# A change to a kernel

A Trainium2 kernel in raw Bass. Each change is traced through the code before it is run; then its result is given, and at the end why.

## The inputs

From the reference program:

~~~python
kernel_name = 'mk_early_fusion_d1_tok_img2048_r4_8fb439'
~~~

The reference program's inputs, by name, type and shape:

~~~text
x: float32 [8, 256, 64, 2]
txt: float32 [8, 77, 512]
L0_tok_log_dt: float32 [256]
L0_tok_B_ri: float32 [256, 64, 2]
L0_tok_inv_A_real: float32 [256, 64]
L0_tok_A_imag: float32 [256, 64]
L0_attn_w_qkv: float32 [512, 1536]
L0_attn_w_out: float32 [512, 512]
L0_attn_decay_param: float32 [16]
L0_ffn_w1: float32 [2048, 512]
L0_ffn_b1: float32 [2048]
L0_ffn_gamma: float32 [2048]
L0_ffn_beta: float32 [2048]
L0_ffn_w2: float32 [512, 2048]
L0_ffn_b2: float32 [512]
~~~

## The kernel

This version passes the check below. Parts that the changes do not touch are left out, as marked.

~~~python
import concourse.bass as bass
from concourse import mybir
from contextlib import ExitStack
P = 128
BATCH = 8
N_ROWS = 256
N_STATE = 64
TXT = 77
D = 512
SEQ = N_ROWS + TXT
HEADS = 16
FF = 2048
STEP_T = P // BATCH
TILES = -(-SEQ // STEP_T)
SEQ_PAD = TILES * STEP_T
ROW_TILES = N_ROWS // STEP_T
LAST_T = SEQ - (TILES - 1) * STEP_T
PAIRS = N_ROWS // 2
TP = STEP_T // 2
LO = 64
HI = D // LO
DC = D // P
FC = FF // P
FG = FF // 512
LN_EPS = 1e-5
QUANT_EPS = 1e-5
DEN_EPS = 1e-6
ROUND = 12582912.0
def early_fusion_kernel(nc, x, txt, log_dt, B_ri, inv_A_real, A_imag, w_qkv, w_out, decay_param,
# ... lines 30 to 35 left out
    MULT, ADD, SUB, MAX, MIN = ALU.mult, ALU.add, ALU.subtract, ALU.max, ALU.min
    tokens = nc.dram_tensor("token_rows", (BATCH, SEQ_PAD, D), f32, kind="Internal").ap()
    ctx = ExitStack()
    with ctx:
        def sb(name, shape, dt=f32):
            return ctx.enter_context(nc.sbuf_tensor(name, shape, dt))
        def sem(name):
            return ctx.enter_context(nc.semaphore(name))
        wqkv_sb = sb("wqkv_sb", [P, DC, 3 * D])
        wout_sb = sb("wout_sb", [P, DC, D])
# ... lines 46 to 52 stand in the diff
        coef = sb("coef", [P, 2, PAIRS, BATCH])
        low = sb("low", [P, 2, TP, LO])
        high = sb("high", [P, 2, TP, P])
        kprod = sb("kprod", [P, 2, TP * LO])
        kst = sb("kst", [P, TP * LO])
        h_sb = sb("h_sb", [P, 2, D])
        xn = sb("xn", [P, D])
        xT = sb("xT", [P, DC, P])
        attn_work = sb("attn_work", [P, 4 * 2 * D])
        eqk = attn_work[:, 0:2 * D].rearrange("p (a n) -> p a n", a=2)
        rqk = attn_work[:, 2 * D:4 * D].rearrange("p (a n) -> p a n", a=2)
# ... lines 64 to 88 stand in the diff
        par = high[:, :, :, :].rearrange("p a b c -> p (a b) c")
        p_ia, p_im, p_zp, p_zi, p_1m, p_1p, p_den, p_u, p_v, p_ar, p_ai, p_gr, p_gi = (
# ... lines 91 to 94 left out
        round_up, round_down, neg_half = col(0), col(1), col(2)
        mean1, rstd1, ve1 = col(4, 2), col(6), col(7)
        mean2, rstd2, ve2 = col(8, 2), col(10), col(11)
        mean3, rstd3, ve3 = col(12, 2), col(14), col(15)
        am2, ra2, sc2, am3, ra3, sc3, inv3 = (col(16 + i) for i in range(7))
        r1 = col(23)
        amx2, amx3 = col(24), col(25)
        w_abs, w_mean, w_scale = col(26, 2), col(28, 2), col(30, 2)
        hdt, ldt, ddt = col(32, 2), col(34, 2), col(36, 2)
        dec = col(40, DC)
        dec_e = col(44, DC)
# ... lines 106 to 112 stand in the diff
        par_in = sem("par_in"); x_in = sem("x_in"); wqkv_in = sem("wqkv_in"); wout_in = sem("wout_in")
        w1_in = sem("w1_in"); w2_in = sem("w2_in"); bc_in = sem("bc_in"); txt_in = sem("txt_in")
        dec_in = sem("dec_in"); zero_in = sem("zero_in"); b2_in = sem("b2_in")
        const_done = sem("const_done"); bias_done = sem("bias_done"); dA_out = sem("dA_out"); gp_const = sem("gp_const")
        par_exp = sem("par_exp"); dec_exp = sem("dec_exp")
        ct_ready = sem("ct_ready"); planes_T = sem("planes_T"); planes_out = sem("planes_out")
        tables_ready = sem("tables_ready"); dve_chain = sem("dve_chain"); dec_ready = sem("dec_ready")
        high_clear = sem("high_clear")
        w_abs_done = sem("w_abs_done"); w_sum_done = sem("w_sum_done"); w_ternary = sem("w_ternary")
        wT_done = sem("wT_done"); wT_out = sem("wT_out"); scan_clear = sem("scan_clear")
        low_prod = sem("low_prod"); k_operands = sem("k_operands"); k_mm = sem("k_mm")
        kst_ready = sem("kst_ready"); k_stored = sem("k_stored")
        h_in = sem("h_in"); st1 = sem("st1"); mv1 = sem("mv1"); ve1_ready = sem("ve1_ready")
        rstd1_ready = sem("rstd1_ready")
        xn_ready = sem("xn_ready"); xn_T = sem("xn_T"); xT_ready = sem("xT_ready")
        qkv_done = sem("qkv_done"); exps_ready = sem("exps_ready"); phi_ready = sem("phi_ready")
# ... lines 129 to 134 stand in the diff
        ra2_ready = sem("ra2_ready"); sc2_ready = sem("sc2_ready"); z1_ready = sem("z1_ready")
        z1_T = sem("z1_T"); xqT_ready = sem("xqT_ready"); h1b_ready = sem("h1b_ready")
        ff1_done = sem("ff1_done"); gpre_ready = sem("gpre_ready"); gelu_ready = sem("gelu_ready")
        st3 = sem("st3"); mv3 = sem("mv3"); ve3_ready = sem("ve3_ready"); rstd3_ready = sem("rstd3_ready")
        yg_ready = sem("yg_ready"); y_ready = sem("y_ready"); amx3_ready = sem("amx3_ready")
# ... lines 140 to 146 stand in the diff
        def wait_apart(eng, semaphore, value):
            if not is_static(value):
                eng.to_reg(value)
            eng.wait_ge(const_done, 1)
            eng.wait_ge(semaphore, value)
        def wait_reuse(eng, semaphore, value):
            if not is_static(value) or value > 0:
                eng.wait_ge(semaphore, value)
        def all_steps(eng, step):
# ... lines 156 to 158 left out
                step(i * 2, 0, True)
                step(i * 2 + 1, 1, True)
# ... lines 161 to 167 stand in the diff
        def has(s, ahead):
            return not is_static(s) or 0 <= s + ahead < TILES
        @block.sync
        def _(sp):
            sp.dma_start(ldt, log_dt.rearrange("(q r) -> q r", r=2)).then_inc(par_in, 16)
            sp.dma_start(p_ia, inv_A_real.rearrange("(q r) n -> q (r n)", r=2)).then_inc(par_in, 16)
            sp.dma_start(p_im, A_imag.rearrange("(q r) n -> q (r n)", r=2)).then_inc(par_in, 16)
            sp.dma_start(b_raw, B_ri.rearrange("(q r) n z -> q (r n z)", r=2)).then_inc(par_in, 16)
            sp.dma_start(x_raw, x.rearrange("c (q r) n z -> q c (r n z)", r=2)).then_inc(x_in, 16)
# ... lines 177 to 193 left out
            def load_h(t, half):
                sp.dma_start(h_sb[:, half, :],
                             tokens[:, bass.ds(t * STEP_T, STEP_T), :].rearrange("c t f -> c t f")
                             ).then_inc(h_in, 16)
            def store_rows(t):
                sp.wait_ge(kst_ready, t + 1)
                for r in range(2):
                    for c in range(BATCH):
                        src = kst[r * 64 + c * HI:r * 64 + (c + 1) * HI, :].rearrange("a (q b) -> a q b", b=LO)
                        dst = tokens[c, bass.ds(t * STEP_T + r, TP, step=2), :] if is_static(t) else \
                            tokens[c, bass.ds(t * STEP_T, STEP_T), :].rearrange("(q r) l -> r q l", r=2)[r]
                        if is_static(t):
                            dst = tokens[c, t * STEP_T:(t + 1) * STEP_T, :].rearrange(
# ... lines 207 to 235 stand in the diff
            sp.wait_ge(wT_out, FC)
            sp.dma_start(b2_bc, b2.rearrange("(a n) -> a n", a=1).to_broadcast([P, D])).then_inc(b2_in, 16)
            sp.wait_ge(wT_out, 2 * FC)
            for dst, src in ((b1_bc, b1), (gamma_bc, gamma), (beta_bc, beta)):
                sp.dma_start(dst, src.rearrange("(a n) -> a n", a=1).to_broadcast([P, FF])).then_inc(bc_in, 16)
            sp.wait_ge(txt_in, 16)
            sp.wait_ge(zero_in, 16 * BATCH)
            all_steps(sp, step)
            sp.wait_ge(out_stored, 16 * (TILES - 1 + BATCH))
        @block.gpsimd
        def _(pool):
            nc.gpsimd.memset(kst[:, :], 0.0).then_inc(gp_const, 1)
            nc.gpsimd.memset(ident[:, :], 0.0).then_inc(gp_const, 1)
            nc.gpsimd.memset(neg_half, -0.5).then_inc(gp_const, 1)
# ... lines 250 to 255 stand in the diff
                    q = slice(q0, q0 + TP)
                else:
                    q = bass.ds(q0, TP)
                def lo(r):
                    return tab[:, r, 0, q, :].unsqueeze(2).to_broadcast([P, TP, 8, 8])
                def mid(r):
                    return tab[:, r, 1, q, :].unsqueeze(3).to_broadcast([P, TP, 8, 8])
# ... lines 263 to 279 left out
            def coefs(t):
                q0 = t * TP
                q = slice(q0, q0 + TP) if is_static(t) else bass.ds(q0, TP)
                def co(r):
                    return coef[:, r, q, :].unsqueeze(3).to_broadcast([P, TP, 8, 8])
                def top(r):
                    return tab[:, r, 2, q, :].unsqueeze(2).to_broadcast([P, TP, 8, 8])
                prod = [kprod[:, i, :].rearrange("p (q j i) -> p q j i", j=8, i=8) for i in range(2)]
                n = 14 * t
                for r, (a0, b0, a1, b1_, op) in enumerate(
                        ((co(0), top(0), co(1), top(1), ADD), (co(1), top(0), co(0), top(1), SUB))):
                    wait_apart(pool, low_prod, n + 6 + 4 * r)
                    nc.gpsimd.tensor_tensor(prod[0], a0, b0, MULT).then_inc(low_prod, 1)
                    nc.gpsimd.tensor_tensor(prod[1], a1, b1_, MULT).then_inc(low_prod, 1)
                    pool.wait_ge(low_prod, n + 6 + 4 * r + 2)
                    for e in range(2):
                        ins = nc.gpsimd.tensor_tensor(
                            high[64 * e:64 * e + 64, r, :, 64 * e:64 * e + 64],
                            kprod[64 * e:64 * e + 64, 0, :].rearrange("p (q j) -> p q j", q=TP),
                            kprod[64 * e:64 * e + 64, 1, :].rearrange("p (q j) -> p q j", q=TP), op)
                        ins.then_inc(low_prod, 1)
                pool.wait_ge(low_prod, n + 14)
                nc.gpsimd.sem_inc(k_operands, 1)
            def rstd(t, ve, ve_sem, dst, dst_sem):
                pool.wait_ge(ve_sem, t + 1)
                nc.gpsimd.tensor_tensor(dst, ve, neg_half, ALU.pow).then_inc(dst_sem, 1)
# ... lines 306 to 317 stand in the diff
                    if is_static(s):
# ... lines 319 to 324 stand in the diff
            pool.wait_ge(high_clear, 1)
            pool.wait_ge(tables_ready, 1)
            for t in (0, 1):
                powers(t)
                coefs(t)
# ... lines 330 to 333 left out
        def _(act):
# ... lines 335 to 348 left out
            def w_evacuate(i0, dst):
                for i in range(i0, i0 + FC):
                    act.wait_ge(wT_done, i + 1)
                    nc.scalar.activation(dst(i - i0), ps_f[i % 2][:, :].rearrange("p (a n) -> p a n", a=4),
                                         ACT.Identity, bias=round_down).then_inc(wT_out, 1)
            def rows_out(t):
                act.wait_ge(k_mm, t + 1)
                if not is_static(t) or t > 0:
                    act.wait_ge(k_stored, t * (16 * N_KDMA))
                else:
# ... lines 359 to 398 stand in the diff
                                         ACT.Identity, bias=round_down).then_inc(xqT_ready, 1)
            w_sum(w1_raw, w1_in, w1T[:, :, :].rearrange("p a n -> p (a n)"), 0)
            rows_out(0)
            rows_out(1)
            w_evacuate(0, lambda f: w1T[:, :, f * P:(f + 1) * P])
            step(-2, 0, True)
            w_sum(w2_raw, w2_in, w2T[:, :, :].rearrange("p a n -> p (a n)"), 1)
            w_evacuate(FC, lambda i: w2T[:, 4 * (i % 4):4 * (i % 4) + 4, (i // 4) * P:(i // 4 + 1) * P])
            step(-1, 1, True)
            all_steps(act, step)
        @block.vector
        def _(dve):
            count = [0]
            def link(ins):
                count[0] += 1
                ins.then_inc(dve_chain, 1)
                dve.wait_ge(dve_chain, count[0])
# ... lines 416 to 425 stand in the diff
            def halves(plane):
                return plane.rearrange("p (r n) -> p r n", r=2)
            hdt_b = hdt.unsqueeze(2).to_broadcast([P, 2, N_STATE])
            link(V.tensor_tensor(halves(p_zp), halves(p_zp), hdt_b, MULT))
            link(V.tensor_tensor(halves(p_zi), halves(p_im), hdt_b, MULT))
            link(V.tensor_scalar(p_1m, p_zp, -1.0, 1.0, MULT, ADD))
            link(V.tensor_scalar(p_1p, p_zp, 1.0, None, ADD))
# ... lines 433 to 454 left out
            u = [prep[:, i, 0:1024].rearrange("p (c n) -> p c n", c=BATCH) for i in range(2)]
            link(V.tensor_tensor(u[0], cz[:, 0], gr_b, MULT))
            link(V.tensor_tensor(u[1], cz[:, 1], gi_b, MULT))
            link(V.tensor_tensor(ct[:, 0], u[0], u[1], SUB))
            link(V.tensor_tensor(u[0], cz[:, 0], gi_b, MULT))
            link(V.tensor_tensor(u[1], cz[:, 1], gr_b, MULT))
            V.scalar_tensor_tensor(ct[:, 1], u[0], -1.0, u[1], MULT, SUB).then_inc(ct_ready, 1)
            dve.wait_ge(planes_T, 1)
# ... lines 463 to 469 stand in the diff
                    dve.wait_ge(planes_out, 4)
                V.tensor_tensor(prep[:, 0, 0:P], r0, r0, MULT)
                V.tensor_tensor(prep[:, 1, 0:P], i0, i0, MULT)
                link(V.scalar_tensor_tensor(i1, r0, 2.0, i0, MULT, MULT))
                link(V.tensor_tensor(r1_, prep[:, 0, 0:P], prep[:, 1, 0:P], SUB))
# ... lines 475 to 482 left out
            for k in (1, 2):
# ... lines 484 to 492 left out
                ins = V.tensor_tensor(tab[:, 1, :, :, n:2 * n], w[0], w[1], ADD)
# ... lines 494 to 505 left out
            def ternary(raw, i):
# ... lines 507 to 509 left out
                for j in range(4):
                    part = raw[:, 2048 * j:2048 * (j + 1)]
# ... lines 512 to 521 left out
            def norm1_apply(t, half):
                dve.wait_ge(rstd1_ready, t + 1)
                if not is_static(t) or t > 0:
                    dve.wait_ge(xn_T, t)
                V.tensor_scalar(xn[:, :], h_sb[:, half, :], mean1[:, 0:1], rstd1, SUB, MULT
                                ).then_inc(xn_ready, 1)
            def feature_maps(t):
                for n, i in enumerate((1, 0)):
                    dve.wait_ge(exps_ready, 4 * t + 2 * n + 2)
                    V.scalar_tensor_tensor(kx[:, 1, :] if i else eqk[:, 0, :], eqk[:, i, :], 1.0, rqk[:, i, :],
                                           MIN, ADD).then_inc(phi_ready, 1)
                dve.wait_ge(phi_ready, 2 * t + 1)
                V.tensor_tensor(kx[:, 0, :], kx[:, 1, :], ps_v[:, :], MULT).then_inc(kv_ready, 1)
                state = scan.rearrange("p a (k c t) -> p a k c t", k=DC, c=BATCH)
                first = kx.rearrange("p a (k c t) -> p a k c t", k=DC, c=BATCH)
# ... lines 537 to 548 stand in the diff
                    V.tensor_tensor_scan(scan[:, a, :], decay_pattern[:, :], kx[:, a, :], 0.0, MULT, ADD
                                         ).then_inc(scanned, 1)
                dve.wait_ge(phi_ready, 2 * t + 2)
                dve.wait_ge(scanned, 2 * t + 1)
# ... lines 553 to 568 stand in the diff
                dve.wait_ge(h1_ready, t + 1)
                V.bn_stats(stats2, h1[:, half, :]).then_inc(st2, 1)
# ... lines 571 to 573 left out
                V.tensor_scalar(ve2, mean2[:, 1:2], LN_EPS, None, ADD).then_inc(ve2_ready, 1)
            def quantise1(t, half):
# ... lines 576 to 580 left out
                V.tensor_reduce(amx2, xc, AX.X, MAX, apply_absolute_value=True).then_inc(amx2_ready, 1)
                dve.wait_ge(amx2_ready, t + 1)
                V.tensor_scalar(am2, amx2, QUANT_EPS, None, MAX).then_inc(am2_ready, 1)
                dve.wait_ge(am2_ready, t + 1)
                V.reciprocal(ra2, am2).then_inc(ra2_ready, 1)
                V.tensor_scalar(r1, am2, w_mean[:, 0:1], 1.0 / 127.0, MULT, MULT).then_inc(r1_ready, 1)
                dve.wait_ge(ra2_ready, t + 1)
# ... lines 588 to 611 stand in the diff
                dve.wait_ge(y_ready, t + 1)
                V.tensor_reduce(amx3, y, AX.X, MAX, apply_absolute_value=True).then_inc(amx3_ready, 1)
                dve.wait_ge(amx3_ready, t + 1)
# ... lines 615 to 652 stand in the diff
            dve.wait_ge(wT_out, 2 * FC)
            step(-1, 1, True)
            dve.wait_ge(bc_in, 48)
            dve.wait_ge(b2_in, 16)
            all_steps(dve, step)
        @block.tensor
        def _(pe):
            def T(dst, src):
                return nc.tensor.transpose(dst, src, ident[:, :])
            pe.wait_ge(const_done, 1)
            pe.wait_ge(ct_ready, 1)
            T(ps_t[:, 0:P], p_ar)
            T(ps_t[:, P:2 * P], p_ai).then_inc(planes_T, 1)
            for bank, r, c0 in ((ps_q, 0, 0), (ps_k, 0, 4), (ps_v, 1, 0), (ps_f0, 1, 4)):
                for c in range(4):
                    ins = T(bank[:, c * P:(c + 1) * P], ct[:, r, c0 + c, :])
# ... lines 669 to 675 stand in the diff
                    pe.wait_ge(w_ternary, 4 * i + order(n)[0] + 1)
                    if FC * i + n >= 2:
                        pe.wait_ge(wT_out, FC * i + n - 1)
                    for a in range(4):
                        ins = T(ps_f[n % 2][:, a * P:(a + 1) * P], raw[:, order(n)[1 + a]:order(n)[1 + a] + P])
                    ins.then_inc(wT_done, 1)
            def rows_mm(t):
                pe.wait_ge(k_operands, t + 1)
                if not is_static(t) or t > 0:
                    pe.wait_ge(kst_ready, t)
                for q in range(TP):
                    for r in range(2):
# ... lines 688 to 703 stand in the diff
                                                   wqkv_sb[:, k, w0 + f * P:w0 + (f + 1) * P], xT[:, k, :],
# ... lines 705 to 765 stand in the diff
                        pe.wait_ge(xT_ready, s + 3)
                    for k in range(DC):
                        ins = T(ps_t[:, k * P:(k + 1) * P], xc[:, k * P:(k + 1) * P])
                    ins.then_inc(z1_T, 1)
            pe.wait_ge(planes_out, 4)
            pe.wait_ge(dA_out, 1)
            w_total(0)
# ... lines 773 to 778 stand in the diff
            w_total(1)
            w_transpose(1, w2_raw, lambda n: (n // 4, *((n // 4) * FF + (4 * (n % 4) + a) * P for a in range(4))))
# ... lines 781 to 804 left out
~~~

## The check

Each version is built for the chip and then run in the instruction-level simulator with its race detector on. The run must end, and the outputs must be finite and agree with the reference within bounds. A version can fail by a data race, a semaphore race, a deadlock, NaN or inf, wrong values, a read of memory that it has not written, or a refusal by the build. The simulator fills memory that was never written with NaN and refuses most reads of bytes that still belong to an earlier tile.

## Change 1, to the kernel above

~~~diff
--- before.py
+++ after.py
@@ -46,7 +46,9 @@
         w1T = sb("w1T", [P, DC, FF], bf16)
         w2T = sb("w2T", [P, FC, D], bf16)
         ident = sb("ident", [P, P])
-        head_ones = sb("head_ones", [P, P])
+        ones = sb("ones", [P, P])
+        head_sum = sb("head_sum", [P, DC, HEADS])
+        head_spread = sb("head_spread", [HEADS, D])
         decay_pattern = sb("decay_pattern", [P, D])
         small = sb("small", [P, 96])
         tab = sb("tab", [P, 2, 3, PAIRS, 8])
@@ -64,25 +66,24 @@
         kx = attn_work[:, 4 * D:6 * D].rearrange("p (a n) -> p a n", a=2)
         scan = attn_work[:, 6 * D:8 * D].rearrange("p (a n) -> p a n", a=2)
         squares = attn_work[:, 0:2 * 9 * P].rearrange("p (r l n) -> p r l n", r=2, l=9)
-        outT = sb("outT", [P, D])
-        ones = outT[:, 0:P]
+        den_inv = rqk[0:HEADS, 1, 0:P]
         arena = sb("arena", [P, 2, FC * D])
         w1_raw = arena[:, 0, :]
         w2_raw = arena[:, 1, :]
-        g = arena[:, 0, 0:FF]
-        y = arena[:, 0, FF:2 * FF]
-        z3 = arena[:, 0, 2 * FF:3 * FF]
-        yqT = arena[:, 0, 3 * FF:3 * FF + FF // 2].bitcast(bf16).rearrange("p (f n) -> p f n", f=FC)
+        ff = [arena[:, 0, 0:FF], arena[:, 0, FF:2 * FF]]
+        yqT = arena[:, 0, 2 * FF:2 * FF + FF // 2].bitcast(bf16).rearrange("p (f n) -> p f n", f=FC)
+        FREE = 2 * FF + FF // 2
+        b2_bc = arena[:, 0, FREE:FREE + D]
+        xqT = arena[:, 0, FREE + D:FREE + D + D // 2].bitcast(bf16).rearrange("p (f n) -> p f n", f=DC)
+        outT = arena[:, 0, FREE + 2 * D:FREE + 3 * D]
         b1_bc = arena[:, 1, 0:FF]
         gamma_bc = arena[:, 1, FF:2 * FF]
         beta_bc = arena[:, 1, 2 * FF:3 * FF]
         LATE = 3 * FF
-        b2_bc = arena[:, 0, 3 * FF + FF // 2:3 * FF + FF // 2 + D]
         h1 = arena[:, 1, LATE:LATE + 2 * D].rearrange("p (a n) -> p a n", a=2)
         xc = arena[:, 1, LATE + 2 * D:LATE + 3 * D]
         out_sb = arena[:, 1, LATE + 3 * D:LATE + 4 * D]
-        xqT = arena[:, 0, 3 * FF + FF // 2 + D:3 * FF + FF // 2 + D + D // 2].bitcast(bf16).rearrange(
-            "p (f n) -> p f n", f=DC)
+        carry = arena[:, 0, FREE + 3 * D:FREE + 3 * D + 64].rearrange("p (a k c) -> p a k c", a=2, k=DC)
         x_raw = arena[:, 1, 0:2048].rearrange("p (c n) -> p c n", c=BATCH)
         prep = arena[:, 1, 2048:2048 + 3072].rearrange("p (a n) -> p a n", a=2)
         ct = arena[:, 1, 5120:5120 + 2048].rearrange("p (r c n) -> p r c n", r=2, c=BATCH)
@@ -106,7 +107,6 @@
         stats1 = col(48, 6)
         stats2 = col(54, 6)
         stats3 = col(60, 24)
-        carry = sb("carry", [P, 2, DC, BATCH])
         banks = [ctx.enter_context(nc.psum_tensor(f"bank{i}", [P, 512], f32)) for i in range(8)]
         ps_t, ps_q, ps_k, ps_v, ps_f0, ps_f1, ps_o, ps_s = banks
         ps_f = [ps_f0, ps_f1]
@@ -129,6 +129,7 @@
         kv_ready = sem("kv_ready"); carry_ready = sem("carry_ready"); carried = sem("carried")
         scanned = sem("scanned"); qs_ready = sem("qs_ready"); num_ready = sem("num_ready")
         den_done = sem("den_done"); den_clipped = sem("den_clipped"); dinv_ready = sem("dinv_ready")
+        spread_done = sem("spread_done")
         outT_ready = sem("outT_ready"); wout_done = sem("wout_done"); h1_ready = sem("h1_ready")
         st2 = sem("st2"); mv2 = sem("mv2"); ve2_ready = sem("ve2_ready"); rstd2_ready = sem("rstd2_ready")
         xc_ready = sem("xc_ready"); amx2_ready = sem("amx2_ready"); am2_ready = sem("am2_ready")
@@ -140,7 +141,7 @@
         am3_ready = sem("am3_ready"); ra3_ready = sem("ra3_ready"); sc3_ready = sem("sc3_ready")
         z3_ready = sem("z3_ready"); z3_T = sem("z3_T"); yqT_ready = sem("yqT_ready")
         ff2_done = sem("ff2_done"); out_ready = sem("out_ready"); out_stored = sem("out_stored")
-        r1_ready = sem("r1_ready")
+        r1_ready = sem("r1_ready"); inv3_ready = sem("inv3_ready")
         N_KDMA = 16
         K_LEAD = 4
         block = ctx.enter_context(nc.Block())
@@ -161,7 +162,7 @@
             with eng.Fori(6, 9) as i:
                 step(i * 2, 0, False)
                 step(i * 2 + 1, 1, False)
-            for s in (18, 19, 20):
+            for s in range(18, TILES + 1):
                 step(s, s % 2, False)
         def is_static(v):
             return isinstance(v, int)
@@ -207,29 +208,32 @@
                                 "(q r) l -> r q l", r=2)[r]
                         sp.dma_start(dst.rearrange("q (a b) -> a q b", b=LO), src).then_inc(k_stored, 16)
             def step(s, half, rows):
-                if not is_static(s):
-                    stored = sp.snap((s + 3) * (16 * N_KDMA))
-                    summed = sp.snap(s + 1)
-                    sp.wait_ge(const_done, 1)
-                if has(s, 2):
-                    if not is_static(s) or s >= 0:
-                        sp.wait_ge(h1_ready, s + 1 if is_static(s) else summed)
-                    if rows:
-                        sp.wait_ge(k_stored, stored if not is_static(s) else (s + 3) * (16 * N_KDMA))
-                    else:
-                        sp.wait_ge(k_stored, ROW_TILES * 16 * N_KDMA)
-                    load_h(s + 2, half)
-                if rows:
-                    store_rows(s + K_LEAD)
-                if not is_static(s) or s >= 0:
-                    sp.wait_ge(out_ready, s + 1)
-                    if not is_static(s) or s < TILES - 1:
-                        sp.dma_start(out[:, bass.ds(s * STEP_T, STEP_T), :], out_sb).then_inc(out_stored, 16)
+                if has(s, 3):
+                    stored = (s + 4) * (16 * N_KDMA) if rows else ROW_TILES * 16 * N_KDMA
+                    summed = s + 2
+                    if not is_static(s):
+                        stored = sp.snap(stored) if rows else stored
+                        summed = sp.snap(summed)
+                if has(s, -1):
+                    sp.wait_ge(out_ready, s)
+                    if not is_static(s) or s < TILES:
+                        sp.dma_start(out[:, bass.ds((s - 1) * STEP_T, STEP_T), :], out_sb
+                                     ).then_inc(out_stored, 16)
                     else:
                         for c in range(BATCH):
                             sp.dma_start(out[c, (TILES - 1) * STEP_T:SEQ, :],
                                          out_sb[c * STEP_T:c * STEP_T + LAST_T, :]).then_inc(out_stored, 16)
+                if has(s, 3):
+                    sp.wait_ge(const_done, 1)
+                    if not is_static(s) or s >= -1:
+                        sp.wait_ge(h1_ready, summed)
+                    sp.wait_ge(k_stored, stored)
+                    load_h(s + 3, 1 - half)
+                if rows:
+                    store_rows(s + K_LEAD)
             store_rows(0)
+            sp.wait_ge(k_stored, 16 * N_KDMA)
+            load_h(0, 0)
             store_rows(1)
             step(-2, 0, True)
             step(-1, 1, True)
@@ -250,6 +254,20 @@
             pool.wait_ge(gp_const, 3)
             nc.gpsimd.affine_select(out=ident[:, :], in_=ident[:, :], compare_op=ALU.not_equal, fill=1.0,
                                     base=0, pattern=[[-1, P]], channel_multiplier=1).then_inc(const_done, 1)
+            nc.gpsimd.memset(head_sum[:, :, :], 1.0).then_inc(gp_const, 1)
+            nc.gpsimd.memset(head_spread[:, :], 1.0).then_inc(gp_const, 1)
+            pool.wait_ge(gp_const, 5)
+            nc.gpsimd.affine_select(out=head_sum[:, :, :], in_=head_sum[:, :, :], compare_op=ALU.is_ge, fill=0.0,
+                                    base=0, pattern=[[P, DC], [-32, HEADS]], channel_multiplier=1
+                                    ).then_inc(gp_const, 1)
+            nc.gpsimd.affine_select(out=head_spread[:, :], in_=head_spread[:, :], compare_op=ALU.is_ge, fill=0.0,
+                                    base=0, pattern=[[1, D]], channel_multiplier=-32).then_inc(gp_const, 1)
+            pool.wait_ge(gp_const, 7)
+            nc.gpsimd.affine_select(out=head_sum[:, :, :], in_=head_sum[:, :, :], compare_op=ALU.is_ge, fill=0.0,
+                                    base=31, pattern=[[-P, DC], [32, HEADS]], channel_multiplier=-1
+                                    ).then_inc(gp_const, 1)
+            nc.gpsimd.affine_select(out=head_spread[:, :], in_=head_spread[:, :], compare_op=ALU.is_ge, fill=0.0,
+                                    base=31, pattern=[[-1, D]], channel_multiplier=32).then_inc(gp_const, 1)
             def powers(t):
                 q0 = t * TP
                 if is_static(t):
@@ -306,12 +324,10 @@
             def step(s, half, rows):
                 if has(s, 2):
                     rstd(s + 2, ve1, ve1_ready, rstd1, rstd1_ready)
-                if rows and not (is_static(s) and False):
+                if rows:
                     powers(s + K_LEAD)
-                if not is_static(s) or s >= 0:
+                if has(s, 0):
                     rstd(s, ve3, ve3_ready, rstd3, rstd3_ready)
-                if rows:
-                    coefs(s + K_LEAD)
                 if has(s, 1):
                     rstd(s + 1, ve2, ve2_ready, rstd2, rstd2_ready)
                     pool.wait_ge(xc_ready, s + 2)
@@ -319,6 +335,8 @@
                         pool.wait_ge(b2_in, 16)
                     nc.gpsimd.tensor_tensor(h1[:, 1 - half, :], h1[:, 1 - half, :], b2_bc, ADD
                                             ).then_inc(h1b_ready, 1)
+                if rows:
+                    coefs(s + K_LEAD)
             pool.wait_ge(ct_ready, 1)
             pool.wait_ge(planes_T, 1)
             nc.gpsimd.memset(high[:, :, :, :], 0.0).then_inc(high_clear, 1)
@@ -359,40 +377,40 @@
                     act.wait_ge(zero_in, 16 * BATCH)
                 nc.scalar.activation(kst[:, :], ps_s[:, :], ACT.Copy).then_inc(kst_ready, 1)
             def step(s, half, rows):
-                ff = not is_static(s) or s >= 0
-                if has(s, 1):
-                    t = s + 1
-                    act.wait_ge(qkv_done, 3 * t + 3)
-                    if not is_static(s) or s >= 0:
-                        act.wait_ge(outT_ready, t)
-                    for i, src in ((1, ps_k), (0, ps_q)):
-                        nc.scalar.activation(eqk[:, i, :], src[:, :], ACT.Exp).then_inc(exps_ready, 1)
-                        nc.scalar.activation(rqk[:, i, :], src[:, :], ACT.Relu).then_inc(exps_ready, 1)
-                if ff:
+                if has(s, -1):
+                    t = s - 1
+                    wait_reuse(act, ff2_done, t)
                     for j in range(FG):
-                        act.wait_ge(gpre_ready, 4 * s + j + 1)
-                        nc.scalar.activation(g[:, 512 * j:512 * j + 512], g[:, 512 * j:512 * j + 512],
-                                             ACT.Gelu).then_inc(gelu_ready, 1)
+                        act.wait_ge(z3_T, 4 * t + j + 1)
+                        nc.scalar.activation(yqT[:, 4 * j:4 * j + 4, :],
+                                             ps_f[j % 2][:, :].rearrange("p (a n) -> p a n", a=4),
+                                             ACT.Identity, bias=round_down).then_inc(yqT_ready, 1)
                 if has(s, 2):
                     t = s + 2
                     act.wait_ge(xn_T, t + 1)
-                    if not is_static(s) or t > 0:
-                        act.wait_ge(qkv_done, 3 * t)
+                    wait_reuse(act, qkv_done, 3 * t)
                     nc.scalar.activation(xT[:, :, :], ps_t[:, :].rearrange("p (a n) -> p a n", a=DC),
                                          ACT.Copy).then_inc(xT_ready, 1)
+                if has(s, 0):
+                    for j in range(FG):
+                        act.wait_ge(gpre_ready, 4 * s + j + 1)
+                        part = ff[half][:, 512 * j:512 * j + 512]
+                        nc.scalar.activation(part, part, ACT.Gelu).then_inc(gelu_ready, 1)
+                if has(s, 2):
+                    t = s + 2
+                    wait_reuse(act, outT_ready, t)
+                    for n, (i, src) in enumerate(((1, ps_k), (0, ps_q))):
+                        act.wait_ge(qkv_done, 3 * t + 1 + n)
+                        nc.scalar.activation(eqk[:, i, :], src[:, :], ACT.Exp).then_inc(exps_ready, 1)
+                        nc.scalar.activation(rqk[:, i, :], src[:, :], ACT.Relu).then_inc(exps_ready, 1)
+                if has(s, 0):
+                    act.wait_ge(sc3_ready, s + 1)
+                    for j in range(FG):
+                        part = ff[half][:, 512 * j:512 * j + 512]
+                        nc.scalar.activation(part, part, ACT.Identity, bias=round_up, scale=sc3
+                                             ).then_inc(z3_ready, 1)
                 if rows:
                     rows_out(s + K_LEAD)
-                if ff:
-                    act.wait_ge(sc3_ready, s + 1)
-                    for j in range(FG):
-                        nc.scalar.activation(z3[:, 512 * j:512 * j + 512], y[:, 512 * j:512 * j + 512],
-                                             ACT.Identity, bias=round_up, scale=sc3).then_inc(z3_ready, 1)
-                    wait_reuse(act, ff2_done, s)
-                    for j in range(FG):
-                        act.wait_ge(z3_T, 4 * s + j + 1)
-                        nc.scalar.activation(yqT[:, 4 * j:4 * j + 4, :],
-                                             ps_f[j % 2][:, :].rearrange("p (a n) -> p a n", a=4),
-                                             ACT.Identity, bias=round_down).then_inc(yqT_ready, 1)
                 if has(s, 1):
                     act.wait_ge(z1_T, s + 2)
                     nc.scalar.activation(xqT, ps_t[:, :].rearrange("p (a n) -> p a n", a=DC),
@@ -416,10 +434,7 @@
             V = nc.vector
             link(V.memset(round_up, ROUND))
             V.memset(round_down, -ROUND).then_inc(bias_done, 1)
-            link(V.memset(ones, 1.0))
-            link(V.memset(head_ones[:, :], 0.0))
-            for j in range(4):
-                V.memset(head_ones[32 * j:32 * j + 32, 32 * j:32 * j + 32], 1.0)
+            link(V.memset(ones[:, :], 1.0))
             dve.wait_ge(par_in, 64)
             dve.wait_ge(par_exp, 2)
             link(V.tensor_scalar(hdt, ddt, 0.5, None, MULT))
@@ -463,7 +478,6 @@
             V.tensor_copy(squares[:, :, 0, :], ps_t[:, 0:2 * P].rearrange("p (r n) -> p r n", r=2)
                           ).then_inc(dA_out, 1)
             dve.wait_ge(dA_out, 1)
-            link(V.memset(carry[:, :, :, :], 0.0))
             for i in range(8):
                 r0, i0, r1_, i1 = squares[:, 0, i], squares[:, 1, i], squares[:, 0, i + 1], squares[:, 1, i + 1]
                 if i == 0:
@@ -537,12 +551,12 @@
                 if not is_static(t) or t > 0:
                     dve.wait_ge(scanned, 2 * t)
                 for a in range(2):
-                    V.tensor_tensor(carry[:, a, :, :], state[:, a, :, :, STEP_T - 1],
+                    V.tensor_tensor(carry[:, a], state[:, a, :, :, STEP_T - 1],
                                     dec.unsqueeze(2).to_broadcast([P, DC, BATCH]), MULT).then_inc(carry_ready, 1)
                 dve.wait_ge(kv_ready, t + 1)
                 for a in range(2):
                     dve.wait_ge(carry_ready, 2 * t + 1 + a)
-                    V.tensor_tensor(first[:, a, :, :, 0], first[:, a, :, :, 0], carry[:, a, :, :], ADD
+                    V.tensor_tensor(first[:, a, :, :, 0], first[:, a, :, :, 0], carry[:, a], ADD
                                     ).then_inc(carried, 1)
                 for a in (1, 0):
                     dve.wait_ge(carried, 2 * t + 2)
@@ -553,16 +567,16 @@
                 V.tensor_tensor(rqk[:, 0, :], eqk[:, 0, :], scan[:, 1, :], MULT).then_inc(qs_ready, 1)
                 dve.wait_ge(scanned, 2 * t + 2)
                 V.tensor_tensor(eqk[:, 0, :], eqk[:, 0, :], scan[:, 0, :], MULT).then_inc(num_ready, 1)
+            def invert(t):
+                dve.wait_ge(den_done, t + 1)
+                V.tensor_scalar(den_inv, ps_k[0:HEADS, 0:P], DEN_EPS, None, MAX).then_inc(den_clipped, 1)
+                dve.wait_ge(den_clipped, t + 1)
+                V.reciprocal(den_inv, den_inv).then_inc(dinv_ready, 1)
             def divide(t):
-                dve.wait_ge(den_done, t + 1)
-                V.tensor_scalar(rqk[:, 1, :], ps_k[:, :], DEN_EPS, None, MAX).then_inc(den_clipped, 1)
-                dve.wait_ge(den_clipped, t + 1)
-                V.reciprocal(rqk[:, 1, :], rqk[:, 1, :]).then_inc(dinv_ready, 1)
-                dve.wait_ge(dinv_ready, t + 1)
+                dve.wait_ge(spread_done, t + 1)
                 dve.wait_ge(num_ready, t + 1)
-                if not is_static(t) or t > 0:
-                    dve.wait_ge(wout_done, t)
-                V.tensor_tensor(outT[:, :], eqk[:, 0, :], rqk[:, 1, :], MULT).then_inc(outT_ready, 1)
+                wait_reuse(dve, wout_done, t)
+                V.tensor_tensor(outT[:, :], eqk[:, 0, :], ps_q[:, :], MULT).then_inc(outT_ready, 1)
             def residual1(t, half):
                 dve.wait_ge(wout_done, t + 1)
                 V.tensor_tensor(h1[:, half, :], h_sb[:, half, :], ps_o[:, :], ADD).then_inc(h1_ready, 1)
@@ -588,24 +602,25 @@
                 V.tensor_scalar(sc2, ra2, 127.0, None, MULT).then_inc(sc2_ready, 1)
                 dve.wait_ge(sc2_ready, t + 1)
                 V.tensor_scalar(xc, xc, sc2, ROUND, MULT, ADD).then_inc(z1_ready, 1)
-            def bias1(t):
-                if is_static(t) or True:
-                    dve.wait_ge(r1_ready, t + 1)
+            def bias1(t, half):
+                dve.wait_ge(r1_ready, t + 1)
+                wait_reuse(dve, z3_T, 4 * (t - 1))
                 for j in range(FG):
                     dve.wait_ge(ff1_done, 4 * t + j + 1)
-                    V.scalar_tensor_tensor(g[:, 512 * j:512 * j + 512], ps_f[j % 2][:, :], r1,
+                    V.scalar_tensor_tensor(ff[half][:, 512 * j:512 * j + 512], ps_f[j % 2][:, :], r1,
                                            b1_bc[:, 512 * j:512 * j + 512], MULT, ADD).then_inc(gpre_ready, 1)
-            def norm3(t):
+            def norm3(t, half):
                 for j in range(FG):
                     dve.wait_ge(gelu_ready, 4 * t + j + 1)
-                    V.bn_stats(stats3[:, 6 * j:6 * j + 6], g[:, 512 * j:512 * j + 512]).then_inc(st3, 1)
+                    V.bn_stats(stats3[:, 6 * j:6 * j + 6], ff[half][:, 512 * j:512 * j + 512]).then_inc(st3, 1)
                 wait_apart(dve, st3, 4 * t + 4)
                 V.bn_aggr(mean3, stats3).then_inc(mv3, 1)
                 dve.wait_ge(mv3, t + 1)
                 V.tensor_scalar(ve3, mean3[:, 1:2], LN_EPS, None, ADD).then_inc(ve3_ready, 1)
-                wait_reuse(dve, z3_ready, 4 * t)
-                V.scalar_tensor_tensor(y, g, mean3[:, 0:1], gamma_bc, SUB, MULT).then_inc(yg_ready, 1)
-            def quantise3(t):
+                V.scalar_tensor_tensor(ff[half], ff[half], mean3[:, 0:1], gamma_bc, SUB, MULT
+                                       ).then_inc(yg_ready, 1)
+            def quantise3(t, half):
+                y = ff[half]
                 dve.wait_ge(rstd3_ready, t + 1)
                 dve.wait_ge(yg_ready, t + 1)
                 V.scalar_tensor_tensor(y, y, rstd3, beta_bc, MULT, ADD).then_inc(y_ready, 1)
@@ -615,38 +630,40 @@
                 V.tensor_scalar(am3, amx3, QUANT_EPS, None, MAX).then_inc(am3_ready, 1)
                 dve.wait_ge(am3_ready, t + 1)
                 V.reciprocal(ra3, am3).then_inc(ra3_ready, 1)
-                V.tensor_scalar(inv3, am3, w_mean[:, 1:2], 1.0 / 127.0, MULT, MULT)
+                V.tensor_scalar(inv3, am3, w_mean[:, 1:2], 1.0 / 127.0, MULT, MULT).then_inc(inv3_ready, 1)
                 dve.wait_ge(ra3_ready, t + 1)
+                wait_reuse(dve, z3_ready, 4 * t)
                 V.tensor_scalar(sc3, ra3, 127.0, None, MULT).then_inc(sc3_ready, 1)
             def residual2(t, half):
                 dve.wait_ge(ff2_done, t + 1)
-                dve.wait_ge(sc3_ready, t + 1)
+                dve.wait_ge(inv3_ready, t + 1)
                 dve.wait_ge(h1b_ready, t + 1)
                 wait_reuse(dve, out_stored, 16 * t)
                 V.scalar_tensor_tensor(out_sb, ps_o[:, :], inv3, h1[:, half, :], MULT, ADD
                                        ).then_inc(out_ready, 1)
             def step(s, half, rows):
-                ff = not is_static(s) or s >= 0
-                if has(s, 1):
-                    feature_maps(s + 1)
-                if ff:
-                    bias1(s)
                 if has(s, 2):
                     norm1(s + 2, half)
                 if has(s, 1):
-                    divide(s + 1)
+                    feature_maps(s + 1)
                 if has(s, 2):
                     norm1_apply(s + 2, half)
-                if ff:
-                    norm3(s)
+                if has(s, 1):
+                    invert(s + 1)
+                if has(s, 0):
+                    bias1(s, half)
+                if has(s, 1):
+                    divide(s + 1)
+                if has(s, -1):
+                    residual2(s - 1, 1 - half)
+                if has(s, 0):
+                    norm3(s, half)
                 if has(s, 1):
                     residual1(s + 1, 1 - half)
-                if ff:
-                    quantise3(s)
+                if has(s, 0):
+                    quantise3(s, half)
                 if has(s, 1):
                     quantise1(s + 1, 1 - half)
-                if ff:
-                    residual2(s, half)
             ternary(w1_raw, 0)
             step(-2, 0, True)
             ternary(w2_raw, 1)
@@ -669,7 +686,7 @@
                 ins.then_inc(planes_T, 1)
             def w_total(i):
                 pe.wait_ge(w_abs_done, i + 1)
-                nc.tensor.matmul(ps_t[:, 0:1], ones, w_abs[:, i:i + 1], start=True, stop=True
+                nc.tensor.matmul(ps_t[:, 0:1], ones[:, :], w_abs[:, i:i + 1], start=True, stop=True
                                  ).then_inc(w_sum_done, 1)
             def w_transpose(i, raw, order):
                 for n in range(FC):
@@ -688,16 +705,18 @@
                         ins = nc.tensor.matmul(ps_s[:, q * LO:(q + 1) * LO], high[:, r, q, :], low[:, r, q, :],
                                                start=(r == 0), stop=(r == 1))
                 ins.then_inc(k_mm, 1)
-            def project(t):
+            def project(t, parts):
                 pe.wait_ge(xT_ready, t + 1)
-                for bank, w0 in ((ps_k, D), (ps_q, 0), (ps_v, 2 * D)):
-                    if not is_static(t) or t > 0:
-                        if bank is ps_k:
-                            pe.wait_ge(den_clipped, t)
-                        elif bank is ps_q:
-                            pe.wait_ge(exps_ready, 4 * t)
-                        else:
-                            pe.wait_ge(kv_ready, t)
+                for part, n in parts:
+                    if part == "k":
+                        bank, w0 = ps_k, D
+                        wait_reuse(pe, den_clipped, t)
+                    elif part == "q":
+                        bank, w0 = ps_q, 0
+                        wait_reuse(pe, outT_ready, t)
+                    else:
+                        bank, w0 = ps_v, 2 * D
+                        wait_reuse(pe, kv_ready, t)
                     for f in range(DC):
                         for k in range(DC):
                             ins = nc.tensor.matmul(bank[:, f * P:(f + 1) * P],
@@ -705,61 +724,71 @@
                                                    start=(k == 0), stop=(k == DC - 1))
                     ins.then_inc(qkv_done, 1)
             def step(s, half, rows):
-                ff = not is_static(s) or s >= 0
-                if ff:
+                if has(s, -1):
+                    t = s - 1
+                    for j in range(FG):
+                        pe.wait_ge(z3_ready, 4 * t + j + 1)
+                        if j < 2:
+                            pe.wait_ge(gpre_ready, 4 * t + 3 + j)
+                        else:
+                            pe.wait_ge(yqT_ready, 4 * t + j - 1)
+                        for a in range(4):
+                            f = 4 * j + a
+                            ins = T(ps_f[j % 2][:, a * P:(a + 1) * P], ff[1 - half][:, f * P:(f + 1) * P])
+                        ins.then_inc(z3_T, 1)
+                    pe.wait_ge(h1_ready, s + 1 if has(s, 0) else s)
+                    for f in range(FC):
+                        if f % 4 == 0:
+                            pe.wait_ge(yqT_ready, 4 * t + f // 4 + 1)
+                        ins = nc.tensor.matmul(ps_o[:, :], yqT[:, f, :], w2T[:, f, :],
+                                               start=(f == 0), stop=(f == FC - 1))
+                    ins.then_inc(ff2_done, 1)
+                if has(s, 1):
+                    pe.wait_ge(qs_ready, s + 2)
+                    pe.wait_ge(exps_ready, 4 * (s + 1) + 2)
+                    for k in range(DC):
+                        ins = nc.tensor.matmul(ps_k[0:HEADS, 0:P], head_sum[:, k, :], rqk[:, 0, k * P:(k + 1) * P],
+                                               start=(k == 0), stop=(k == DC - 1))
+                    ins.then_inc(den_done, 1)
+                if has(s, 2):
+                    pe.wait_ge(xn_ready, s + 3)
+                    if has(s, 0):
+                        pe.wait_ge(xqT_ready, s + 1)
+                    for k in range(DC):
+                        ins = T(ps_t[:, k * P:(k + 1) * P], xn[:, k * P:(k + 1) * P])
+                    ins.then_inc(xn_T, 1)
+                if has(s, 0):
                     pe.wait_ge(xqT_ready, s + 1)
-                    wait_reuse(pe, yqT_ready, 4 * s)
                     for j in range(FG):
                         if j >= 2:
                             pe.wait_ge(gpre_ready, 4 * s + j - 1)
+                        elif has(s, -1):
+                            pe.wait_ge(yqT_ready, 4 * s - 1 + j)
                         for k in range(DC):
                             ins = nc.tensor.matmul(ps_f[j % 2][:, :], xqT[:, k, :],
                                                    w1T[:, k, 512 * j:512 * j + 512],
                                                    start=(k == 0), stop=(k == DC - 1))
                         ins.then_inc(ff1_done, 1)
                 if has(s, 1):
-                    pe.wait_ge(qs_ready, s + 2)
-                    pe.wait_ge(exps_ready, 4 * (s + 1) + 2)
-                    nc.tensor.matmul(ps_k[:, :], head_ones[:, :], rqk[:, 0, :], start=True, stop=True
-                                     ).then_inc(den_done, 1)
-                if has(s, 2):
-                    pe.wait_ge(xn_ready, s + 3)
-                    if ff or (is_static(s) and s == -1 and False):
-                        pe.wait_ge(xqT_ready, s + 1)
+                    pe.wait_ge(dinv_ready, s + 2)
+                    pe.wait_ge(exps_ready, 4 * (s + 1) + 4)
                     for k in range(DC):
-                        ins = T(ps_t[:, k * P:(k + 1) * P], xn[:, k * P:(k + 1) * P])
-                    ins.then_inc(xn_T, 1)
-                if has(s, 1):
+                        ins = nc.tensor.matmul(ps_q[:, k * P:(k + 1) * P], head_spread[:, k * P:(k + 1) * P],
+                                               den_inv, start=True, stop=True)
+                    ins.then_inc(spread_done, 1)
+                    if has(s, 2):
+                        project(s + 2, (("k", 0),))
                     pe.wait_ge(outT_ready, s + 2)
-                    if ff:
-                        wait_reuse(pe, out_ready, s)
+                    if has(s, -1):
+                        pe.wait_ge(out_ready, s)
                     for k in range(DC):
                         ins = nc.tensor.matmul(ps_o[:, :], outT[:, k * P:(k + 1) * P], wout_sb[:, k, :],
                                                start=(k == 0), stop=(k == DC - 1))
                     ins.then_inc(wout_done, 1)
+                if has(s, 2):
+                    project(s + 2, (("q", 1), ("v", 2)) if has(s, 1) else (("k", 0), ("q", 1), ("v", 2)))
                 if rows:
                     rows_mm(s + K_LEAD)
-                if has(s, 2):
-                    project(s + 2)
-                if ff:
-                    for j in range(FG):
-                        pe.wait_ge(z3_ready, 4 * s + j + 1)
-                        if j < 2:
-                            pe.wait_ge(gpre_ready, 4 * s + 3 + j)
-                        else:
-                            pe.wait_ge(yqT_ready, 4 * s + j - 1)
-                        for a in range(4):
-                            f = 4 * j + a
-                            ins = T(ps_f[j % 2][:, a * P:(a + 1) * P], z3[:, f * P:(f + 1) * P])
-                        ins.then_inc(z3_T, 1)
-                    if has(s, 1):
-                        pe.wait_ge(h1_ready, s + 2)
-                    for f in range(FC):
-                        if f % 4 == 0:
-                            pe.wait_ge(yqT_ready, 4 * s + f // 4 + 1)
-                        ins = nc.tensor.matmul(ps_o[:, :], yqT[:, f, :], w2T[:, f, :],
-                                               start=(f == 0), stop=(f == FC - 1))
-                    ins.then_inc(ff2_done, 1)
                 if has(s, 1):
                     pe.wait_ge(z1_ready, s + 2)
                     if has(s, 2):
@@ -773,6 +802,7 @@
             rows_mm(0)
             rows_mm(1)
             w_transpose(0, w1_raw, lambda n: (n // 4, *(n * D + a * P for a in range(4))))
+            pe.wait_ge(gp_const, 9)
             pe.wait_ge(wqkv_in, 16)
             pe.wait_ge(wout_in, 16)
             step(-2, 0, True)
~~~

### Trace

1. Hunks, in order.
- Buffers: `head_ones` [P,P] becomes `ones`, `head_sum` [P,4,16] and `head_spread` [16,512].
- Arena: `den_inv` aliases rqk[0:16,1,0:128]. `g`, `y`, `z3` become `ff[0]`, `ff[1]`. `yqT`, `b2_bc`, `xqT`, `outT` and `carry` get new offsets in arena half 0.
- The separate `carry` goes; semaphores `spread_done` and `inv3_ready` are added.
- `all_steps` tail: 18, 19, 20 becomes 18..TILES.
- SP: loads run one tile earlier, output stores one step later; `load_h(0, 0)` moves into the prologue.
- GpSimd: mask building (gp_const 4..9); `coefs` moves to the end of the step.
- ACT: `yqT` of tile s-1 first, Exp/Relu for s+2.
- DVE: the carry memset goes; `invert`/`divide` are split; the step is reordered, residual2 for s-1.
- PE: denominator through ps_k[0:16], spread through ps_q, `project` split, FF2 of s-1 first, wait on gp_const 9.

2. Space. Removed per partition: head_ones 512 B, outT 2048 B, carry 64*4 = 256 B, in all 2816. Added: ones 512, head_sum 64*4 = 256, head_spread 2048 (a 16-partition tensor still reserves its bytes on every partition), in all 2816. Net zero. In arena half 0, FREE = 4096+1024 = 5120; b2_bc 5120..5632, xqT 5632..5888, outT 6144..6656, carry 6656..6720, under 8192 and disjoint.

3. Do the moved buffers overwrite w1_raw while it is in use? outT, carry and b2_bc lie inside w1_raw. The first DVE writes are in `step(-1, 1, True)`, after `dve.wait_ge(wT_out, 2 * FC)`; the b2 load follows `sp.wait_ge(wT_out, FC)`. The transposes of w1 are read out by then. Closed.

4. Is carry read before it is written? `feature_maps(0)` writes `carry[:, a]` from `state * dec` and then waits `carry_ready` before the add, so the removed memset of carry supplied nothing to the add. The values depend on scan having been cleared; the lines that clear it are left out.

5. Masks. Waits 5 and 7 on gp_const separate the memset and the two selects. head_sum keeps 0 <= 128k+p-32h <= 31; head_spread keeps 0 <= n-32h <= 31. Both give 32 channels per head, 16 heads. The PE waits gp_const 9 = 3+2+2+2 before its first step. Operands: lhsT [128,16] with rhs [128,128] gives ps_k[0:16,0:128]; lhsT [16,128] with rhs [16,128] gives 128 rows of ps_q. All legal.

6. Bank reuse for tile 0. The den matmul waits exps_ready 2, which follows both ACT reads of ps_k (key is first). Spread waits exps_ready 4, after both reads of ps_q. `project` of k for tile 1 waits den_clipped 1, of q waits outT_ready 1. The ACT's Relu into rqk[:,1] for tile 1 waits outT_ready 1, which follows spread_done 1 and therefore the read of den_inv. These hold.

7. SP prologue, by number. N_KDMA = 16, so one row tile adds 256 to k_stored. store_rows(0); wait 256; load tile 0 into half 0; store_rows(1). step(-2): stored = 2*256 = 512, load tile 1 into half 1, store_rows(2). step(-1): summed = 1, stored = 3*256 = 768; wait h1_ready 1, wait k_stored 768, load tile 2 into half 0, then `store_rows(s + K_LEAD)` = store_rows(3), which begins with `sp.wait_ge(kst_ready, 4)`. Only after step(-1) come `sp.wait_ge(wT_out, FC)` and the b2 load with `.then_inc(b2_in, 16)`.

8. Can h1_ready 1 arrive? residual1(0) is in DVE step(-1) and needs wout_done 1, from outT_ready 1, from the den and spread matmuls. On the GpSimd side only rstd1 for tile 1 is needed, and that comes first in its step. It arrives. SP therefore passes on to `kst_ready >= 4`.

9. Who raises kst_ready to 4? `rows_out(3)` in ACT step(-1), after `act.wait_ge(k_mm, 4)`. k_mm 4 comes from PE `rows_mm(3)`, which starts with `pe.wait_ge(k_operands, 4)`. k_operands is raised by `nc.gpsimd.sem_inc(k_operands, 1)` at the end of `coefs`: tiles 0 and 1 in the prologue loop, 2 in step(-2), 3 in step(-1). So the fourth increment is coefs(3).

10. Where does coefs(3) stand now? In GpSimd step(-1) the order is rstd1 for tile 1, powers(3), then the `has(s, 1)` block with s+1 = 0: rstd2 for tile 0, `pool.wait_ge(xc_ready, s + 2)`, and, because of `if is_static(s):`, `pool.wait_ge(b2_in, 16)`; then the h1 + b2 add. The added `if rows: coefs(s + K_LEAD)` follows it. Before the change, coefs stood ahead of this block, so tile 3's operands did not depend on b2.

11. Is there another way out of b2_in 16? The only shown DMA that raises b2_in is the one after SP's step(-1). It writes b2_bc inside w1_raw, so an early copy would conflict with the weights. In step(-2), has(-2, 1) is false, so GpSimd does not wait there; step(-1) is the first wait. The cycle is: SP store_rows(3) needs kst_ready 4; ACT rows_out(3) needs k_mm 4; PE rows_mm(3) needs k_operands 4; GpSimd coefs(3) needs b2_in 16; the b2 load is behind store_rows(3) in SP's program. Each wait blocks its own instruction stream. No schedule breaks it.

12. Remaining places, briefly. Lines 156 to 158 of `all_steps` are left out; whether step 0 is peeled, so that `has(s, -1)` is false there, is not shown. It does not matter before the stop, since SP never reaches `all_steps`. In the steady loop the same wait on b2_in is skipped for register-valued s. The in-place FF path and the delayed residual2 lie after the block.

13. Weighing. Steps 2 to 6 show no earlier race or bad read in the printed prologue; scan's clearing cannot be seen. The ring in step 11 is certain on every schedule and is met before the first output store. The forecast is a deadlock: SP stays at kst_ready 4 and GpSimd at b2_in 16, with ACT and PE stopped behind them.

Verdict before the run: it deadlocks (chance of passing: 3 in 100).

### Result

The version failed with a semaphore race.

~~~text
SemaphoreRace: SP (I-115) increments semaphore 135:h_in from 16 to 32 and is not ordered after DVE (I-1716)'s wait for it >= 16, which can be met by SP (I-95) (incremented it to 16) and also by this update: on hardware the wait may pass after either.
~~~

## Trying a fix

SP (I-115) raises h_in from 16 to 32, and DVE (I-1716) waits for h_in at 16, which SP (I-95) supplies. The first is `load_h(1, 1)` in SP step(-2), the second `load_h(0, 0)`, added to the prologue. In step(-2) the h1_ready wait is skipped, and neither const_done nor k_stored 512 counts load 0's increments of h_in, so to the detector pieces of both loads can make up 16. The old order put `store_rows(2)` between them, whose kst_ready 3 follows xn_T 1. The repair tried here orders load 1 after load 0's increments; an SP wait on h_in suffices without involving DVE. From load 2 on, h1_ready follows the preceding norm1. Separately, the b2_in cycle of step 11 remains; its load moves ahead of step(-1), keeping the late coefs.

~~~diff
--- before.py
+++ after.py
@@ -236,8 +236,9 @@
             load_h(0, 0)
             store_rows(1)
+            sp.wait_ge(h_in, 16)
             step(-2, 0, True)
-            step(-1, 1, True)
             sp.wait_ge(wT_out, FC)
             sp.dma_start(b2_bc, b2.rearrange("(a n) -> a n", a=1).to_broadcast([P, D])).then_inc(b2_in, 16)
+            step(-1, 1, True)
             sp.wait_ge(wT_out, 2 * FC)
             for dst, src in ((b1_bc, b1), (gamma_bc, gamma), (beta_bc, beta)):
~~~

The h_in wait completes load 0 before load 1 can count. SP then waits wT_out FC after `store_rows(2)`; kst_ready 3 already follows ACT's first evacuation, so that wait closes no ring, and w1_raw is free for b2_bc. GpSimd gets b2_in before `store_rows(3)` needs coefs(3). Counts and space stay the same. The main risks are in left-out lines: the peeling in all_steps, and scratch that the ternary code may share with the now earlier Exp and Relu. Chance of passing: 77 in 100.

The patched version failed with a data race.

~~~text
PsumBankConflict: PSUM bank conflict (core 0): DVE READ(bank3) and the earlier PE WRITE(bank3) both use PSUM bank 3, partitions 0-31, and nothing orders them: the earlier instruction is PE instruction #412 and engine DVE is only synchronized with PE instructions through #396. Two engines may not access one 2048-byte PSUM bank within the same 32-partition quadrant at the same time, reads included and whether or not their bytes overlap (here partitions 0-127 on PE and 0-127 on DVE): the bank is one single-ported RAM per partition and the hardware does not arbitrate. On trn2 the NEFF runs to completion and NRT reports TRAINIUM_NC_ERROR_TYPE_PSUM_COLLISION (NRT_EXEC_COMPLETED_WITH_ERR, code 1004), a colliding read can return corrupted data and a colliding Activation or DVE write is mostly dropped; measured for every pairing of a PE write, an Activation read or write and a DVE read or write in one block, clean across quadrants and across banks. Order the two with a semaphore wait, or put them on different banks. (neuron-cc's scheduler fences such pairs, in a pass concourse does not run; T
~~~

### A second try, on top of the first

The first fault is gone: its h_in message no longer appears, and a fault it hid shows. Bank 3 is ps_v. DVE's read is the `ps_v` product in `feature_maps`; PE #412 is likely the last v matmul. The sync reaches #396, sixteen back, and `project` issues DC * DC = 16 matmuls per part, k, q, then v. DVE waits exps_ready up to 4t + 4, then its own phi_ready. ACT used to wait qkv_done 3t + 3 before any Exp; the change made that 3t + 1 + n, so the last covers q only, 3t + 2. Nothing covers v. The reader can wait qkv_done 3t + 3 itself. ACT does not read v, so its finer waits can stay. ps_k and ps_q are covered by their own counts, and xT reuse still waits 3t.

~~~diff
--- before.py
+++ after.py
@@ -547,4 +547,5 @@
                                            MIN, ADD).then_inc(phi_ready, 1)
                 dve.wait_ge(phi_ready, 2 * t + 1)
+                dve.wait_ge(qkv_done, 3 * t + 3)
                 V.tensor_tensor(kx[:, 0, :], kx[:, 1, :], ps_v[:, :], MULT).then_inc(kv_ready, 1)
                 state = scan.rearrange("p a (k c t) -> p a k c t", k=DC, c=BATCH)
~~~

The added wait puts DVE behind the third part of the same tile. PE issues that part a step earlier; it needs only kv_ready t and work already ahead of `feature_maps(t)`, so no ring closes. Later increments come from PE in order, after the counted ones. The count holds for every t because each tile adds three. Risks left are one more register-valued wait in the loop, the unseen start of all_steps, and any later reuse error that this conflict hid. Chance of passing: 77 in 100.

The patched version passed the check.

The pass bears out both waits: load 1 starts after load 0 has landed, and the `ps_v` product follows the value projection. It does not show that the `b2_bc` move was needed, since no run tested the move alone, and it is no chip run. Try 2's "Nothing covers v" fails for tiles 0 and 1. `dve.wait_ge(wT_out, 2 * FC)` covers tile 0. `dve.wait_ge(bc_in, 48)` covers tile 1: those loads follow `store_rows(3)`, whose `kst_ready` 4 needs `rows_mm(3)`, which PE issues after the projections of tile 1. ACT's query wait, raised to `3 * t + 3`, would serve as well.

## Why change 1 failed

The rule for `h_in` is in the message and in the Trainium skill's DMA page: engines post their increments separately, so two loads sharing a semaphore can fill a count early. Where a count does fill early, a chip could read stale rows (not run). An increment is safe once ordered after the wait, or after the increments that the wait counted; the patch supplies the second.

The second fault falls under the Trainium skill's PSUM page: two engines may not use one bank in the same quadrant at once, and a chip does not arbitrate. It is also a plain read before the producer is known to be done, so the value projection could be incomplete. Before the change ACT waited for all three projections before its first Exp, and DVE's read of `ps_v`, behind ACT, was covered through it. Splitting that wait by part was right for ACT, but left `ps_v`, the bank that ACT's step never reads, without a wait from tile 2 on.

The trace in hindsight. Step 7 listed both loads, "wait 256; load tile 0" and "load tile 1 into half 1", and recounted `k_stored`, but never asked what orders the second `h_in` increment. It noted that they fill different halves of `h_sb`, which does not keep their increments apart. The removed lines showed the protection that was lost.

The ring of steps 9 to 11 follows from the printed code, but no run showed it: the race stopped the first run, and the first patch had already moved the `b2_bc` load ahead of `step(-1, 1, True)`. Step 13 ranked the ring first and found "no earlier race", which was false: load 1 is issued before it.

Step 6 went through `ps_k` and `ps_q` and never visited `ps_v`, whose reader had been covered through ACT's wait. The run of the first try showed that fault, and the patched version waits for it on DVE.

To carry over. When a change issues a DMA load earlier, check each load against the previous one on the same semaphore: where a wait counts only the earlier loads, the next load may start only after that count is complete or that wait has passed, even if the destinations differ. Loads that are waited for only by their full total, as with `par_in` and its 64, need no such order. When a change lowers a wait's count, check every later reader, on any engine, that was covered through that wait.
